# Raw Bass DLRM tower: ordering the reuse of the two one-hot column buffers on the scalar and vector engines

A Trainium2 kernel in raw Bass, reviewed for correctness before it was run.

## The reference

~~~python
import numpy as np
import jax
import jax.numpy as jnp
def _softmax(x, axis=-1):
    return jax.nn.softmax(x, axis=axis)
def _gelu(x):
    return jax.nn.gelu(x, approximate=True)
def _silu(x):
    return jax.nn.silu(x)
def _sigmoid(x):
    return jax.nn.sigmoid(x)
def _layernorm(x, axis=-1, eps=1e-05):
    m = jnp.mean(x, axis=axis, keepdims=True)
    v = jnp.var(x, axis=axis, keepdims=True)
    return (x - m) / jnp.sqrt(v + eps)
def _scatter_add(tgt, idx, src, axis=0):
    return tgt.at[idx].add(src)
def _segment_sum(src, seg, n):
    return jax.ops.segment_sum(src, seg, n)
kernel_name = 'mk_dlrm_tower_d1_rec_r8_d1968b'
def setup_inputs(seed: int=0):
    np.random.seed(seed)
    _w = jnp.asarray
    def _rec_inputs():
        import jax
        import jax.numpy as jnp
        _tk = jax.random.key(seed)
        ids = jnp.stack([jax.random.randint(jax.random.fold_in(_tk, 200 + f), (512,), 0, v, jnp.int32) for f, v in enumerate([1250, 12500, 1000, 1250, 1000, 1250, 1000, 125000, 1000, 1000, 1250, 12500, 12500, 1000, 1250, 12500, 1250, 1000, 12500, 1000, 12500, 12500, 1000, 12500, 1000, 1000])], axis=1)
        tbl_0 = 0.05 * jax.random.normal(jax.random.fold_in(_tk, 500 + 0), (1250, 128), jnp.float32)
        tbl_1 = 0.05 * jax.random.normal(jax.random.fold_in(_tk, 500 + 1), (12500, 128), jnp.float32)
        tbl_2 = 0.05 * jax.random.normal(jax.random.fold_in(_tk, 500 + 2), (1000, 128), jnp.float32)
        tbl_3 = 0.05 * jax.random.normal(jax.random.fold_in(_tk, 500 + 3), (1250, 128), jnp.float32)
        tbl_4 = 0.05 * jax.random.normal(jax.random.fold_in(_tk, 500 + 4), (1000, 128), jnp.float32)
        tbl_5 = 0.05 * jax.random.normal(jax.random.fold_in(_tk, 500 + 5), (1250, 128), jnp.float32)
        tbl_6 = 0.05 * jax.random.normal(jax.random.fold_in(_tk, 500 + 6), (1000, 128), jnp.float32)
        tbl_7 = 0.05 * jax.random.normal(jax.random.fold_in(_tk, 500 + 7), (125000, 128), jnp.float32)
        tbl_8 = 0.05 * jax.random.normal(jax.random.fold_in(_tk, 500 + 8), (1000, 128), jnp.float32)
        tbl_9 = 0.05 * jax.random.normal(jax.random.fold_in(_tk, 500 + 9), (1000, 128), jnp.float32)
        tbl_10 = 0.05 * jax.random.normal(jax.random.fold_in(_tk, 500 + 10), (1250, 128), jnp.float32)
        tbl_11 = 0.05 * jax.random.normal(jax.random.fold_in(_tk, 500 + 11), (12500, 128), jnp.float32)
        tbl_12 = 0.05 * jax.random.normal(jax.random.fold_in(_tk, 500 + 12), (12500, 128), jnp.float32)
        tbl_13 = 0.05 * jax.random.normal(jax.random.fold_in(_tk, 500 + 13), (1000, 128), jnp.float32)
        tbl_14 = 0.05 * jax.random.normal(jax.random.fold_in(_tk, 500 + 14), (1250, 128), jnp.float32)
        tbl_15 = 0.05 * jax.random.normal(jax.random.fold_in(_tk, 500 + 15), (12500, 128), jnp.float32)
        tbl_16 = 0.05 * jax.random.normal(jax.random.fold_in(_tk, 500 + 16), (1250, 128), jnp.float32)
        tbl_17 = 0.05 * jax.random.normal(jax.random.fold_in(_tk, 500 + 17), (1000, 128), jnp.float32)
        tbl_18 = 0.05 * jax.random.normal(jax.random.fold_in(_tk, 500 + 18), (12500, 128), jnp.float32)
        tbl_19 = 0.05 * jax.random.normal(jax.random.fold_in(_tk, 500 + 19), (1000, 128), jnp.float32)
        tbl_20 = 0.05 * jax.random.normal(jax.random.fold_in(_tk, 500 + 20), (12500, 128), jnp.float32)
        tbl_21 = 0.05 * jax.random.normal(jax.random.fold_in(_tk, 500 + 21), (12500, 128), jnp.float32)
        tbl_22 = 0.05 * jax.random.normal(jax.random.fold_in(_tk, 500 + 22), (1000, 128), jnp.float32)
        tbl_23 = 0.05 * jax.random.normal(jax.random.fold_in(_tk, 500 + 23), (12500, 128), jnp.float32)
        tbl_24 = 0.05 * jax.random.normal(jax.random.fold_in(_tk, 500 + 24), (1000, 128), jnp.float32)
        tbl_25 = 0.05 * jax.random.normal(jax.random.fold_in(_tk, 500 + 25), (1000, 128), jnp.float32)
        _rk = jax.random.fold_in(_tk, 7)
        r_bottom_output = -0.000520686 + 1.00062 * jax.random.normal(jax.random.fold_in(_rk, 101), (512, 128), jnp.float32)
        W_top1 = 0.0456912 * jax.random.normal(jax.random.fold_in(_tk, 801), (479, 512), jnp.float32)
        W_top2 = 0.0441942 * jax.random.normal(jax.random.fold_in(_tk, 802), (512, 256), jnp.float32)
        W_top3 = 0.0625 * jax.random.normal(jax.random.fold_in(_tk, 803), (256, 1), jnp.float32)
        b_top1 = jnp.zeros((512,), jnp.float32)
        b_top2 = jnp.zeros((256,), jnp.float32)
        return (r_bottom_output, ids, tbl_0, tbl_1, tbl_2, tbl_3, tbl_4, tbl_5, tbl_6, tbl_7, tbl_8, tbl_9, tbl_10, tbl_11, tbl_12, tbl_13, tbl_14, tbl_15, tbl_16, tbl_17, tbl_18, tbl_19, tbl_20, tbl_21, tbl_22, tbl_23, tbl_24, tbl_25, W_top1, b_top1, W_top2, b_top2, W_top3)
    r_bottom_output, ids, tbl_0, tbl_1, tbl_2, tbl_3, tbl_4, tbl_5, tbl_6, tbl_7, tbl_8, tbl_9, tbl_10, tbl_11, tbl_12, tbl_13, tbl_14, tbl_15, tbl_16, tbl_17, tbl_18, tbl_19, tbl_20, tbl_21, tbl_22, tbl_23, tbl_24, tbl_25, W_top1, b_top1, W_top2, b_top2, W_top3 = _rec_inputs()
    def _L0_rec_setup():
        import jax, jax.numpy as jnp
        import numpy as np
        NUM_FEATURES = 27
        _TRIU_I, _TRIU_J = np.triu_indices(NUM_FEATURES, k=1)
        key = jax.random.key(seed)
        k1, k2 = jax.random.split(key)
        bottom_output = jax.random.normal(k1, (2048, 128), dtype=jnp.float32)
        embeddings = jax.random.normal(k2, (2048, 26, 128), dtype=jnp.float32)
        return {'bottom_output': bottom_output, 'embeddings': embeddings}
    _L0_rec_all = _L0_rec_setup()
    _L0_rec_in = {k: v for k, v in _L0_rec_all.items() if k in ()}
    del _L0_rec_all
    return {'r_bottom_output': r_bottom_output, 'ids': ids, 'tbl_0': tbl_0, 'tbl_1': tbl_1, 'tbl_2': tbl_2, 'tbl_3': tbl_3, 'tbl_4': tbl_4, 'tbl_5': tbl_5, 'tbl_6': tbl_6, 'tbl_7': tbl_7, 'tbl_8': tbl_8, 'tbl_9': tbl_9, 'tbl_10': tbl_10, 'tbl_11': tbl_11, 'tbl_12': tbl_12, 'tbl_13': tbl_13, 'tbl_14': tbl_14, 'tbl_15': tbl_15, 'tbl_16': tbl_16, 'tbl_17': tbl_17, 'tbl_18': tbl_18, 'tbl_19': tbl_19, 'tbl_20': tbl_20, 'tbl_21': tbl_21, 'tbl_22': tbl_22, 'tbl_23': tbl_23, 'tbl_24': tbl_24, 'tbl_25': tbl_25, 'W_top1': W_top1, 'b_top1': b_top1, 'W_top2': W_top2, 'b_top2': b_top2, 'W_top3': W_top3}
def reference(r_bottom_output, ids, tbl_0, tbl_1, tbl_2, tbl_3, tbl_4, tbl_5, tbl_6, tbl_7, tbl_8, tbl_9, tbl_10, tbl_11, tbl_12, tbl_13, tbl_14, tbl_15, tbl_16, tbl_17, tbl_18, tbl_19, tbl_20, tbl_21, tbl_22, tbl_23, tbl_24, tbl_25, W_top1, b_top1, W_top2, b_top2, W_top3):
    import jax
    import jax.numpy as jnp
    def _L0_rec_ref(bottom_output, embeddings):
        import jax, jax.numpy as jnp
        import numpy as np
        NUM_FEATURES = 27
        _TRIU_I, _TRIU_J = np.triu_indices(NUM_FEATURES, k=1)
        all_emb = jnp.concatenate([bottom_output[:, None, :], embeddings], axis=1)
        gram = jnp.einsum('bfd,bgd->bfg', all_emb, all_emb)
        return gram[:, _TRIU_I, _TRIU_J]
    e = jnp.stack([tbl_0[ids[:, 0]], tbl_1[ids[:, 1]], tbl_2[ids[:, 2]], tbl_3[ids[:, 3]], tbl_4[ids[:, 4]], tbl_5[ids[:, 5]], tbl_6[ids[:, 6]], tbl_7[ids[:, 7]], tbl_8[ids[:, 8]], tbl_9[ids[:, 9]], tbl_10[ids[:, 10]], tbl_11[ids[:, 11]], tbl_12[ids[:, 12]], tbl_13[ids[:, 13]], tbl_14[ids[:, 14]], tbl_15[ids[:, 15]], tbl_16[ids[:, 16]], tbl_17[ids[:, 17]], tbl_18[ids[:, 18]], tbl_19[ids[:, 19]], tbl_20[ids[:, 20]], tbl_21[ids[:, 21]], tbl_22[ids[:, 22]], tbl_23[ids[:, 23]], tbl_24[ids[:, 24]], tbl_25[ids[:, 25]]], axis=1)
    z = _L0_rec_ref(r_bottom_output, e)
    z = z.reshape(z.shape[0], -1)
    h = jnp.concatenate([z, r_bottom_output], axis=1)
    h = jnp.maximum(h @ W_top1 + b_top1, 0.0)
    h = jnp.maximum(h @ W_top2 + b_top2, 0.0)
    y = h @ W_top3
    return y
_drawn_inputs = setup_inputs
def setup_inputs(seed=0):
    import zlib
    import numpy as np
    out = dict(_drawn_inputs(seed))
    spreads = {'b_top1': (0.0, 0.1), 'b_top2': (0.0, 0.1)}
    factors = {}
    for name, (base, spread) in spreads.items():
        noise = np.random.default_rng([zlib.crc32(name.encode()), seed]).standard_normal(out[name].shape)
        drawn = base * np.exp(spread * noise) if base else spread * noise
        out[name] = jnp.asarray(drawn.astype(out[name].dtype))
    for name, factor in factors.items():
        out[name] = (out[name] * factor).astype(out[name].dtype)
    return out
~~~

## The kernel before

This version deadlocked:

~~~text
DeadlockException: Deadlock detected!
simulate(): machine quiescent with 13 timeline(s) still parked — deadlock:
  core 0 I-1552: parked on SemWait { wait: SyncWait { sync_type: semaphore, id: 150, ant_name: Some("cols_used"), wait_mode: sem_ge_imm, wait_value: Some(1), wait_reg: None }, receive_overhead_ns: 8 }
  core 0 I-1554: parked on DeviceAcquire { device: Engine { engine: Activation, component: WAIT_STAGE }, role: OTHER, parts: DeviceParts { mask: 65535, mode: 0 } }
  core 0 I-1556: parked on DeviceAcquire { device: Engine { engine: Activation, component: WAIT_STAGE }, role: OTHER, parts: DeviceParts { mask: 65535, mode: 0 } }
  core 0 I-1558: parked on DeviceAcquire { device: Engine { engine: Activation, component: WAIT_STAGE }, role: OTHER, parts: DeviceParts { mask: 65535, mode: 0 } }
  core 0 I-1559: parked on DeviceAcquire { device: Engine { engine: Activation, component: WAIT_STAGE }, role: OTHER, parts: DeviceParts { mask: 65535, mode: 0 } }
  core 0 I-1561: parked on DeviceAcquire { device: Engine { engine: Activation, component: WAIT_STAGE }, role: OTHER, parts: DeviceParts { mask: 65535, mode: 0 } }
  core 0 I-1834: parked on SemWait { wait: SyncWait { sync_type: semaphore, id: 150, ant_name: Some("cols_used"), wait_mode: sem_ge_imm, wait_value: Some(1), wait_reg: None }, receive_overhead_ns: 7 }
  core 0 I-1836: parked on DeviceAcquire { device: Engine { engine: DVE, component: WAIT_STAGE }, role: OTHER, parts: DeviceParts { mask: 65535, mode: 0 } }
[cut]
~~~

~~~python
from contextlib import ExitStack
import concourse.bass as bass
from concourse import mybir
ALU = mybir.AluOpType
ACT = mybir.ActivationFunctionType
F32 = mybir.dt.float32
F32R = mybir.dt.float32r
I32 = mybir.dt.int32
P = 128
Q = 32
BLK = P // Q
BANK = 512
TABLES = 26
F = TABLES + 1
HALF = F // 2
PAIRS = HALF * F
CH = 3
KP = PAIRS // CH
GRP = 4
HOT_ROWS = 1000
HOT_TABLES = 9
SUB = 8
ACT_SUB = 2
RAW = 2
IDS = 3
FILL = 4
TILE_OF = [1, 0, 2, 3]
SLOT_OF = [1, 0, 1, 2]
def features(heights):
    hot = [i for i, h in enumerate(heights) if h == HOT_ROWS][:HOT_TABLES]
    cold = [i for i in range(TABLES) if i not in hot]
    return [0] + [i + 1 for i in cold] + [i + 1 for i in hot], 1 + len(cold)
def pair_order(order):
    rows = []
    for step in range(1, HALF + 1):
        for f in range(F):
            lo, hi = sorted((order[f], order[(f + step) % F]))
            rows.append(lo * F - lo * (lo + 1) // 2 + hi - lo - 1)
    return rows
def work_order(hot, groups):
    first = [("turn", 0, g) for g in range(groups)] + [("turn", 1, g) for g in range(2)]
    order = []
    for u in range(hot):
        order.append(("hot", u))
        while first and len(order) - u - 1 < (u + 1) * (groups + 2) // hot:
            order.append(first.pop(0))
    order += first
    stages = [(name, 0) for name in ("products", "pairs", "layer1", "hidden", "layer2")]
    stages += [("turn", 1, g) for g in range(2, groups)]
    later = [(name, 1) for name in ("products", "pairs", "layer1", "hidden", "layer2")]
    turns = [("turn", 2, g) for g in range(groups)]
    fill = [("hot", hot + u) for u in range(hot)]
    main = stages + later
    for i, step in enumerate(main):
        order.append(step)
        while fill and (hot - len(fill)) * len(main) < (i + 1) * hot:
            order.append(fill.pop(0))
        if i >= len(stages) and turns:
            order.append(turns.pop(0))
    order += fill + turns
    turns = [("turn", 3, g) for g in range(groups)]
    for name in ("products", "pairs", "layer1", "hidden", "layer2"):
        order.append((name, 2))
        if turns:
            order.append(turns.pop(0))
    order += turns
    order += [(name, 3) for name in ("products", "pairs", "layer1", "hidden", "layer2")]
    return order
def dlrm(nc, bottom, ids, ids_hot, tables, w_pairs, w_bottom, b1, w2, b2, w3, out):
    B, D = bottom.shape
    N1 = w_pairs.shape[1]
    N2 = w2.shape[1]
    T = B // P
    HB = B // 2
    K2 = N1 // P
    FEATS, COLD = features([t.shape[0] for t in tables])
    HOT = F - COLD
    UNITS = 2 * HOT
    GROUPS = [range(f, min(f + GRP, COLD)) for f in range(0, COLD, GRP)]
    NG = len(GROUPS)
    QB = Q // 2
    FULL = (SUB - 1) * P
    REST = HOT_ROWS - FULL
    SPAN = P * F + 8
    ORDER = work_order(HOT, NG)
    fills = [step for step in ORDER if step[0] in ("hot", "turn")]
    NTH = {step: n for n, step in enumerate(fills)}
    with ExitStack() as ctx:
        def sb(name, shape, dt=F32):
            return ctx.enter_context(nc.sbuf_tensor(name, shape, dt))
        def ps(name, shape):
            return ctx.enter_context(nc.psum_tensor(name, shape, F32))
        def sem(name):
            return ctx.enter_context(nc.semaphore(name))
        idx = sb("idx", [P, T, TABLES], I32)
        bot = sb("bot", [P, T, D])
        rows = sb("rows", [P, 2, COLD - 1, D])
        ident = sb("ident", [P, P])
        emb = sb("emb", [P, 3, SPAN])
        raw = sb("raw", [P, RAW, SUB, D])
        hot_hi = sb("hot_hi", [P, HOT, SUB, D], F32R)
        hot_lo = sb("hot_lo", [P, HOT, SUB, D], F32R)
        spread = sb("spread", [P, IDS, HB], I32)
        row_id = sb("row_id", [P, SUB])
        row_neg = sb("row_neg", [P, SUB])
        apart = sb("apart", [P, ACT_SUB, HB])
        onehot = sb("onehot", [P, 2, SUB, HB], F32R)
        gram = sb("gram", [P, F + HALF, Q])
        pairs = sb("pairs", [P, PAIRS])
        z_hi = sb("z_hi", [P, CH, P], F32R)
        z_lo = sb("z_lo", [P, CH, P], F32R)
        h1 = sb("h1", [P, N1])
        h1_hi = sb("h1_hi", [P, K2, P], F32R)
        h1_lo = sb("h1_lo", [P, K2, P], F32R)
        h2 = sb("h2", [P, N2])
        prod = sb("prod", [P, N2])
        y = sb("y", [P, T])
        wb = sb("wb", [P, N1])
        w1_hi = sb("w1_hi", [P, CH, N1], F32R)
        w1_lo = sb("w1_lo", [P, CH, N1], F32R)
        w2_hi = sb("w2_hi", [P, K2, N2], F32R)
        w2_lo = sb("w2_lo", [P, K2, N2], F32R)
        w3s = sb("w3s", [P, N2])
        b2s = sb("b2s", [1, N2])
        ones = sb("ones", [1, P])
        w1_raw = raw[:].rearrange("p r k d -> p (r k d)")[:, 0:CH * N1]
        w2_raw = raw[:].rearrange("p r k d -> p (r k d)")[:, 0:K2 * N2]
        psF = [ps(f"psF{i}", [P, BANK]) for i in range(FILL)]
        psG = ps("psG", [P, 2, BANK])
        psA = ps("psA", [P, BANK])
        psB = ps("psB", [P, BANK])
        ids_in = sem("ids_in")
        bottom_in = sem("bottom_in")
        raw_in = [sem(f"raw_in_{k}") for k in range(HOT)]
        spread_in = [sem(f"spread_in_{i}") for i in range(IDS)]
        w1_in = sem("w1_in")
        w2_in = sem("w2_in")
        wb_in = sem("wb_in")
        w3_in = sem("w3_in")
        rows_in = [[sem(f"rows_in_{s}_{g}") for g in range(NG)] for s in range(T)]
        ident_zero = sem("ident_zero")
        ident_ok = sem("ident_ok")
        ids_ok = sem("ids_ok")
        neg_ok = sem("neg_ok")
        set_ok = sem("set_ok")
        hi_ok = sem("hi_ok")
        lo_ok = sem("lo_ok")
        w_hi_ok = sem("w_hi_ok")
        w_lo_ok = sem("w_lo_ok")
        apart_ok = sem("apart_ok")
        act_cols = sem("act_cols")
        dve_cols = sem("dve_cols")
        cols_used = sem("cols_used")
        filled = sem("filled")
        emptied = sem("emptied")
        gram_ok = sem("gram_ok")
        gram_out = sem("gram_out")
        wrap_ok = sem("wrap_ok")
        pairs_ok = sem("pairs_ok")
        z_ps = sem("z_ps")
        z_hi_ok = sem("z_hi_ok")
        z_lo_ok = sem("z_lo_ok")
        h1_ps = sem("h1_ps")
        h1_ok = sem("h1_ok")
        h1t_ps = sem("h1t_ps")
        h1_hi_ok = sem("h1_hi_ok")
        h1_lo_ok = sem("h1_lo_ok")
        h2_ps = sem("h2_ps")
        h2_ok = sem("h2_ok")
        y_ok = sem("y_ok")
        y_out = sem("y_out")
        block = ctx.enter_context(nc.Block())
        @block.sync
        def _(sp):
            def load_table(k):
                if k >= RAW:
                    sp.wait_ge(lo_ok, k - RAW + 1)
                table = tables[FEATS[COLD + k] - 1]
                sp.dma_start(raw[:, k % RAW, 0:SUB - 1, :],
                             table[0:FULL, :].rearrange("(p k) d -> p k d", k=SUB - 1)).then_inc(raw_in[k], 16)
                sp.dma_start(raw[0:REST, k % RAW, SUB - 1, :], table[FULL:HOT_ROWS, :]).then_inc(raw_in[k], 16)
            def load_ids(u):
                if u >= IDS:
                    sp.wait_ge(act_cols, u - IDS + 1)
                    sp.wait_ge(dve_cols, u - IDS + 1)
                h, k = divmod(u, HOT)
                sp.dma_start(spread[:, u % IDS, :],
                             ids_hot[k:k + 1, h * HB:(h + 1) * HB].to_broadcast((P, HB))).then_inc(spread_in[u % IDS], 16)
            sp.dma_start(idx[:], ids.rearrange("(t p) f -> p t f", p=P)).then_inc(ids_in, 16)
            load_ids(0)
            load_table(0)
            load_ids(1)
            load_table(1)
            load_ids(2)
            sp.dma_start(bot[:], bottom.rearrange("(t p) d -> p t d", p=P)).then_inc(bottom_in, 16)
            for k in range(2, HOT):
                load_table(k)
                load_ids(k + 1)
            sp.wait_ge(lo_ok, HOT)
            sp.dma_start(w1_raw[0:KP, :].rearrange("p (c n) -> p c n", n=N1),
                         w_pairs.rearrange("(c k) n -> k c n", k=KP)).then_inc(w1_in, 16)
            sp.dma_start(w1_raw[KP:KP + 1, 0:N1], b1.rearrange("(a n) -> a n", a=1)).then_inc(w1_in, 16)
            sp.dma_start(wb[:], w_bottom).then_inc(wb_in, 16)
            sp.dma_start(b2s[:], b2.rearrange("(a n) -> a n", a=1)).then_inc(wb_in, 16)
            sp.dma_start(w3s[:], w3.rearrange("n a -> a n").to_broadcast((P, N2))).then_inc(w3_in, 16)
            load_ids(HOT + 1)
            sp.wait_ge(w_lo_ok, 1)
            sp.dma_start(w2_raw.rearrange("p (c n) -> p c n", n=N2),
                         w2.rearrange("(c k) n -> k c n", k=P)).then_inc(w2_in, 16)
            for u in range(HOT + 2, UNITS):
                load_ids(u)
            for s in range(T):
                t = TILE_OF[s]
                sp.wait_ge(y_ok, s + 1)
                sp.dma_start(out[t * P:(t + 1) * P, :], y[:, t:t + 1]).then_inc(y_out, 16)
            sp.wait_ge(y_out, 16 * T)
        @block.gpsimd
        def _(pool):
            nc.gpsimd.iota(row_id[:, 0:SUB - 1], [[1, SUB - 1]], base=0, channel_multiplier=SUB - 1,
                           allow_small_or_imprecise_dtypes=True).then_inc(ids_ok, 1)
            nc.gpsimd.iota(row_id[:, SUB - 1:SUB], [[1, 1]], base=FULL, channel_multiplier=1,
                           allow_small_or_imprecise_dtypes=True).then_inc(ids_ok, 1)
            nc.gpsimd.memset(ident[:], 0.0).then_inc(ident_zero, 1)
            pool.wait_ge(ident_zero, 1)
            nc.gpsimd.affine_select(out=ident[:], in_=ident[:], compare_op=ALU.not_equal, fill=1.0, base=0,
                                    pattern=[[-1, P]], channel_multiplier=1).then_inc(ident_ok, 1)
            pool.wait_ge(ids_in, 16)
            for s in range(T):
                for g, group in enumerate(GROUPS):
                    if s >= 2:
                        pool.wait_ge(filled, NTH["turn", s - 2, g] + 1)
                    for f in group:
                        if f:
                            table = FEATS[f] - 1
                            nc.gpsimd.indirect_dma_start(
                                rows[:, s % 2, f - 1, :], None, tables[table],
                                bass.IndirectOffsetOnAxis(idx[:, TILE_OF[s], table:table + 1], 0)
                            ).then_inc(rows_in[s][g], 16)
        @block.tensor
        def _(pe):
            def split_product(dst, parts, start, stop):
                (a_hi, a_lo), (b_hi, b_lo) = parts
                nc.tensor.matmul(dst, a_hi, b_hi, start=start, stop=False)
                nc.tensor.matmul(dst, a_hi, b_lo, start=False, stop=False)
                return nc.tensor.matmul(dst, a_lo, b_hi, start=False, stop=stop)
            pe.wait_ge(ident_ok, 1)
            for step in ORDER:
                name, s = step[0], step[1]
                if name in ("hot", "turn"):
                    n = NTH[step]
                    if n >= FILL:
                        pe.wait_ge(emptied, n - FILL + 1)
                if name == "hot":
                    u = s
                    h, k = divmod(u, HOT)
                    if h == 0:
                        pe.wait_ge(hi_ok, k + 1)
                        pe.wait_ge(lo_ok, k + 1)
                    pe.wait_ge(act_cols, u + 1)
                    pe.wait_ge(dve_cols, u + 1)
                    for b in range(SUB):
                        kr = P if b < SUB - 1 else REST
                        for part in (hot_hi, hot_lo):
                            last = nc.tensor.matmul(psF[n % FILL][:, 0:HB], part[0:kr, k, b, :],
                                                    onehot[0:kr, u % 2, b, :],
                                                    start=(b == 0 and part is hot_hi),
                                                    stop=(b == SUB - 1 and part is hot_lo))
                    last.then_inc(filled, 1)
                elif name == "turn":
                    g = step[2]
                    if g == 0:
                        pe.wait_ge(bottom_in, 16)
                    pe.wait_ge(rows_in[s][g], 16 * len([f for f in GROUPS[g] if f]))
                    for i, f in enumerate(GROUPS[g]):
                        src = rows[:, s % 2, f - 1, :] if f else bot[:, TILE_OF[s], :]
                        last = nc.tensor.transpose(psF[n % FILL][:, i * P:(i + 1) * P], src, ident[:])
                    last.then_inc(filled, 1)
                elif name == "products":
                    pe.wait_ge(emptied, max(NTH["turn", s, NG - 1], NTH["hot", HOT * (1 + s // 2) - 1]) + 1)
                    pe.wait_ge(set_ok, 1)
                    if s >= 1:
                        pe.wait_ge(gram_out, s)
                    slot = SLOT_OF[s]
                    for q in range(Q):
                        for j in range(BLK):
                            at = (Q * j + q) * F
                            last = nc.tensor.matmul(
                                psG[Q * j:Q * j + Q, q // QB, (q % QB) * F:(q % QB + 1) * F],
                                emb[:, slot, at:at + Q], emb[:, slot, at:at + F], start=True, stop=True)
                    last.then_inc(gram_ok, 1)
                elif name == "pairs":
                    pe.wait_ge(pairs_ok, s + 1)
                    if s >= 1:
                        pe.wait_ge(h1_lo_ok, s)
                    for m in range(CH):
                        last = nc.tensor.transpose(psA[0:KP, m * P:(m + 1) * P],
                                                   pairs[:, m * KP:(m + 1) * KP], ident[:])
                    last.then_inc(z_ps, 1)
                elif name == "layer1":
                    pe.wait_ge(z_hi_ok, s + 1)
                    pe.wait_ge(z_lo_ok, s + 1)
                    if s == 0:
                        pe.wait_ge(w_hi_ok, 1)
                        pe.wait_ge(w_lo_ok, 1)
                        pe.wait_ge(wb_in, 32)
                    else:
                        pe.wait_ge(h2_ok, s)
                    x = emb[:, SLOT_OF[s], 0:P * F].rearrange("p (b f) -> p f b", f=F)[:, 0, :]
                    nc.tensor.matmul(psB[:], x, wb[:], start=True, stop=False)
                    for m in range(CH):
                        kr = KP + (m == 0)
                        last = split_product(psB[:], ((z_hi[0:kr, m, :], z_lo[0:kr, m, :]),
                                                      (w1_hi[0:kr, m, :], w1_lo[0:kr, m, :])),
                                             False, m == CH - 1)
                    last.then_inc(h1_ps, 1)
                elif name == "hidden":
                    pe.wait_ge(h1_ok, s + 1)
                    for c in range(K2):
                        last = nc.tensor.transpose(psA[:, c * P:(c + 1) * P], h1[:, c * P:(c + 1) * P], ident[:])
                    last.then_inc(h1t_ps, 1)
                elif name == "layer2":
                    if s == 0:
                        pe.wait_ge(w_hi_ok, 2)
                        pe.wait_ge(w_lo_ok, 2)
                    nc.tensor.matmul(psB[:, 0:N2], ones[:], b2s[:], start=True, stop=False)
                    pe.wait_ge(h1_hi_ok, s + 1)
                    pe.wait_ge(h1_lo_ok, s + 1)
                    for c in range(K2):
                        last = split_product(psB[:, 0:N2], ((h1_hi[:, c, :], h1_lo[:, c, :]),
                                                            (w2_hi[:, c, :], w2_lo[:, c, :])),
                                             False, c == K2 - 1)
                    last.then_inc(h2_ps, 1)
        @block.scalar
        def _(act):
            def table_hi(k):
                act.wait_ge(raw_in[k], 32)
                nc.scalar.activation(hot_hi[:, k, 0:SUB - 1, :], raw[:, k % RAW, 0:SUB - 1, :], ACT.Copy)
                nc.scalar.activation(hot_hi[0:REST, k, SUB - 1, :], raw[0:REST, k % RAW, SUB - 1, :],
                                     ACT.Copy).then_inc(hi_ok, 1)
            def columns(u):
                act.wait_ge(spread_in[u % IDS], 16 * (u // IDS + 1))
                if u >= 1:
                    act.wait_ge(act_cols, u)
                for b in range(ACT_SUB):
                    last = nc.scalar.activation(apart[:, b, :], spread[:, u % IDS, :], ACT.Abs,
                                                bias=row_neg[:, b:b + 1])
                last.then_inc(apart_ok, 1)
                act.wait_ge(apart_ok, u + 1)
                if u >= 2:
                    act.wait_ge(cols_used, u - 1)
                nc.scalar.activation(onehot[:, u % 2, 0:ACT_SUB, :], apart[:], ACT.Relu,
                                     bias=1.0, scale=-1.0).then_inc(act_cols, 1)
            act.wait_ge(neg_ok, 1)
            columns(0)
            table_hi(0)
            for step in ORDER:
                name, s = step[0], step[1]
                if name in ("hot", "turn"):
                    if name == "hot" and s + 1 < UNITS:
                        if s + 1 < HOT:
                            table_hi(s + 1)
                        columns(s + 1)
                    n = NTH[step]
                    act.wait_ge(filled, n + 1)
                if name == "hot":
                    h, k = divmod(s, HOT)
                    if h == 1:
                        act.wait_ge(gram_ok, 1)
                    dst = emb[:, h:h + 2, 0:P * F].rearrange("p t (b f) -> p f t b", f=F)[:, COLD + k]
                    src = psF[n % FILL][:, 0:HB].rearrange("p (t b) -> p t b", b=P)
                    nc.scalar.activation(dst, src, ACT.Copy).then_inc(emptied, 1)
                elif name == "turn":
                    group = GROUPS[step[2]]
                    if s == 2:
                        act.wait_ge(gram_ok, 1)
                    dst = emb[:, SLOT_OF[s], 0:P * F].rearrange("p (b f) -> p f b", f=F)
                    src = psF[n % FILL][:, 0:len(group) * P].rearrange("p (f b) -> p f b", b=P)
                    nc.scalar.activation(dst[:, group[0]:group[-1] + 1, :], src, ACT.Copy).then_inc(emptied, 1)
                elif name == "products" and s == 0:
                    act.wait_ge(set_ok, 1)
                    act.wait_ge(w1_in, 32)
                    nc.scalar.activation(w1_hi[0:KP + 1, 0, :], w1_raw[0:KP + 1, 0:N1], ACT.Copy)
                    nc.scalar.activation(w1_hi[0:KP, 1:CH, :].rearrange("p c n -> p (c n)"),
                                         w1_raw[0:KP, N1:CH * N1], ACT.Copy).then_inc(w_hi_ok, 1)
                elif name == "pairs":
                    act.wait_ge(z_ps, s + 1)
                    if s >= 1:
                        act.wait_ge(h1_ps, s)
                    nc.scalar.activation(z_hi[0:KP].rearrange("p c b -> p (c b)"), psA[0:KP, 0:CH * P],
                                         ACT.Copy).then_inc(z_hi_ok, 1)
                    if s == 0:
                        act.wait_ge(w2_in, 16)
                        nc.scalar.activation(w2_hi[:].rearrange("p c n -> p (c n)"), w2_raw,
                                             ACT.Copy).then_inc(w_hi_ok, 1)
                elif name == "layer1":
                    act.wait_ge(h1_ps, s + 1)
                    if s >= 1:
                        act.wait_ge(h1t_ps, s)
                    nc.scalar.activation(h1[:], psB[:], ACT.Relu).then_inc(h1_ok, 1)
                elif name == "hidden":
                    act.wait_ge(h1t_ps, s + 1)
                    if s >= 1:
                        act.wait_ge(h2_ps, s)
                    nc.scalar.activation(h1_hi[:].rearrange("p c b -> p (c b)"), psA[:], ACT.Copy).then_inc(h1_hi_ok, 1)
                elif name == "layer2":
                    act.wait_ge(h2_ps, s + 1)
                    if s >= 1:
                        act.wait_ge(y_ok, s)
                    nc.scalar.activation(h2[:], psB[:, 0:N2], ACT.Relu).then_inc(h2_ok, 1)
        @block.vector
        def _(dve):
            def table_lo(k):
                dve.wait_ge(hi_ok, k + 1)
                nc.vector.tensor_tensor(hot_lo[:, k, 0:SUB - 1, :], raw[:, k % RAW, 0:SUB - 1, :],
                                        hot_hi[:, k, 0:SUB - 1, :].bitcast(F32), ALU.subtract)
                nc.vector.tensor_tensor(hot_lo[0:REST, k, SUB - 1, :], raw[0:REST, k % RAW, SUB - 1, :],
                                        hot_hi[0:REST, k, SUB - 1, :].bitcast(F32), ALU.subtract).then_inc(lo_ok, 1)
            def columns(u):
                dve.wait_ge(spread_in[u % IDS], 16 * (u // IDS + 1))
                if u >= 2:
                    dve.wait_ge(cols_used, u - 1)
                own = SUB - ACT_SUB
                src = spread[:, u % IDS, :]
                row = row_id[:, ACT_SUB:SUB]
                nc.vector.tensor_tensor(onehot[:, u % 2, ACT_SUB:SUB, :],
                                        bass.AP(src.tensor, src.offset, [list(src.ap[0]), [0, own], [1, HB]]),
                                        bass.AP(row.tensor, row.offset, [list(row.ap[0]), [1, own], [0, HB]]),
                                        ALU.is_equal).then_inc(dve_cols, 1)
            dve.wait_ge(ids_ok, 2)
            nc.vector.tensor_scalar(row_neg[:], row_id[:], -1.0, None, ALU.mult).then_inc(neg_ok, 1)
            columns(0)
            nc.vector.memset(ones[:], 1.0)
            nc.vector.memset(z_hi[:].bitcast(F32), 1.0)
            nc.vector.memset(z_lo[:].bitcast(F32), 0.0)
            nc.vector.memset(emb[:, :, P * F:SPAN], 0.0).then_inc(set_ok, 1)
            table_lo(0)
            for step in ORDER:
                name, s = step[0], step[1]
                if name == "hot" and s + 1 < UNITS:
                    columns(s + 1)
                    if s + 1 < HOT:
                        table_lo(s + 1)
                elif name == "products":
                    if s == 0:
                        dve.wait_ge(w_hi_ok, 1)
                        nc.vector.tensor_tensor(w1_lo[0:KP + 1, 0, :], w1_raw[0:KP + 1, 0:N1],
                                                w1_hi[0:KP + 1, 0, :].bitcast(F32), ALU.subtract)
                        nc.vector.tensor_tensor(w1_lo[0:KP, 1:CH, :].rearrange("p c n -> p (c n)"),
                                                w1_raw[0:KP, N1:CH * N1],
                                                w1_hi[0:KP, 1:CH, :].rearrange("p c n -> p (c n)").bitcast(F32),
                                                ALU.subtract).then_inc(w_lo_ok, 1)
                    dve.wait_ge(gram_ok, s + 1)
                    src = psG[:, :, 0:QB * F].rearrange("p c (q f) -> p f c q", f=F)
                    nc.vector.transpose(gram[:, 0:F, :], src).then_inc(gram_out, 1)
                    dve.wait_ge(gram_out, s + 1)
                    nc.vector.tensor_copy(gram[:, F:F + HALF, HALF + 1:F],
                                          gram[:, 0:HALF, HALF + 1:F]).then_inc(wrap_ok, 1)
                    dve.wait_ge(wrap_ok, s + 1)
                    if s >= 1:
                        dve.wait_ge(z_ps, s)
                    g = gram[:]
                    cyclic = bass.AP(g.tensor, g.offset + Q, [list(g.ap[0]), [Q, HALF], [Q + 1, F]])
                    nc.vector.tensor_copy(pairs[:].rearrange("p (s f) -> p s f", f=F), cyclic).then_inc(pairs_ok, 1)
                elif name == "pairs":
                    dve.wait_ge(z_hi_ok, s + 1)
                    if s >= 1:
                        dve.wait_ge(h1_ps, s)
                    nc.vector.tensor_tensor(z_lo[0:KP].rearrange("p c b -> p (c b)"), psA[0:KP, 0:CH * P],
                                            z_hi[0:KP].rearrange("p c b -> p (c b)").bitcast(F32),
                                            ALU.subtract).then_inc(z_lo_ok, 1)
                    if s == 0:
                        dve.wait_ge(w_hi_ok, 2)
                        nc.vector.tensor_tensor(w2_lo[:].rearrange("p c n -> p (c n)"), w2_raw,
                                                w2_hi[:].rearrange("p c n -> p (c n)").bitcast(F32),
                                                ALU.subtract).then_inc(w_lo_ok, 1)
                elif name == "hidden":
                    dve.wait_ge(h1_hi_ok, s + 1)
                    if s >= 1:
                        dve.wait_ge(h2_ps, s)
                    nc.vector.tensor_tensor(h1_lo[:].rearrange("p c b -> p (c b)"), psA[:],
                                            h1_hi[:].rearrange("p c b -> p (c b)").bitcast(F32),
                                            ALU.subtract).then_inc(h1_lo_ok, 1)
                elif name == "layer2":
                    dve.wait_ge(h2_ok, s + 1)
                    if s == 0:
                        dve.wait_ge(w3_in, 16)
                    t = TILE_OF[s]
                    nc.vector.tensor_tensor_reduce(prod[:], h2[:], w3s[:], 1.0, 0.0,
                                                   ALU.mult, ALU.add, y[:, t:t + 1]).then_inc(y_ok, 1)
def kernel(**inputs):
    import numpy as np
    import concourse.bacc as bacc
    from concourse.bass_utils import run_bass_kernel_spmd
    nc = bacc.Bacc("TRN2", target_bir_lowering=False, num_devices=1)
    arrays = {}
    def dram(name, array):
        arrays[name] = np.ascontiguousarray(array)
        return nc.dram_tensor(name, arrays[name].shape, mybir.dt.from_np(arrays[name].dtype),
                              kind="ExternalInput").ap()
    order, cold = features([inputs[f"tbl_{i}"].shape[0] for i in range(TABLES)])
    w1 = np.asarray(inputs["W_top1"])
    ids = np.asarray(inputs["ids"])
    args = [
        dram("bottom", inputs["r_bottom_output"]),
        dram("ids", ids),
        dram("ids_hot", ids[:, [f - 1 for f in order[cold:]]].T),
        [dram(f"tbl_{i}", inputs[f"tbl_{i}"]) for i in range(TABLES)],
        dram("w_pairs", w1[pair_order(order)]),
        dram("w_bottom", w1[PAIRS:]),
        dram("b_top1", inputs["b_top1"]),
        dram("w_top2", inputs["W_top2"]),
        dram("b_top2", inputs["b_top2"]),
        dram("w_top3", inputs["W_top3"]),
    ]
    out = nc.dram_tensor("scores", (ids.shape[0], 1), F32, kind="ExternalOutput").ap()
    dlrm(nc, *args, out)
    r = run_bass_kernel_spmd(nc, [arrays], core_ids=[0])
    return r.results[0]["scores"]
~~~

## The change

The kernel gathers nine 1000-row tables with one-hot matmuls, building the one-hot columns for each of 18 units on the scalar and vector engines in two alternating `onehot` buffers. The change drops the separate `cols_used` semaphore. Instead, both builders take the existing PSUM fill counter `filled`, at the count reached by the matmuls of unit `u - 2`, as proof that the buffer is free. `NTH` supplies that count from the shared work order.

~~~diff
--- before.py
+++ after.py
@@ -149,9 +149,8 @@
         w_lo_ok = sem("w_lo_ok")
         apart_ok = sem("apart_ok")
         act_cols = sem("act_cols")
         dve_cols = sem("dve_cols")
-        cols_used = sem("cols_used")
         filled = sem("filled")
         emptied = sem("emptied")
         gram_ok = sem("gram_ok")
         gram_out = sem("gram_out")
@@ -346,9 +345,9 @@
                                                 bias=row_neg[:, b:b + 1])
                 last.then_inc(apart_ok, 1)
                 act.wait_ge(apart_ok, u + 1)
                 if u >= 2:
-                    act.wait_ge(cols_used, u - 1)
+                    act.wait_ge(filled, NTH["hot", u - 2] + 1)
                 nc.scalar.activation(onehot[:, u % 2, 0:ACT_SUB, :], apart[:], ACT.Relu,
                                      bias=1.0, scale=-1.0).then_inc(act_cols, 1)
             act.wait_ge(neg_ok, 1)
             columns(0)
@@ -417,9 +416,9 @@
                                         hot_hi[0:REST, k, SUB - 1, :].bitcast(F32), ALU.subtract).then_inc(lo_ok, 1)
             def columns(u):
                 dve.wait_ge(spread_in[u % IDS], 16 * (u // IDS + 1))
                 if u >= 2:
-                    dve.wait_ge(cols_used, u - 1)
+                    dve.wait_ge(filled, NTH["hot", u - 2] + 1)
                 own = SUB - ACT_SUB
                 src = spread[:, u % IDS, :]
                 row = row_id[:, ACT_SUB:SUB]
                 nc.vector.tensor_tensor(onehot[:, u % 2, ACT_SUB:SUB, :],
~~~

## The check

The check is the build for the chip, then a run in the instruction-level simulator with its race detector on. The run must end, and the outputs must be finite and agree with the reference within bounds. The ways it can end:

A. it passes
B. a data race: two accesses to the same memory (SBUF, PSUM or DRAM) that nothing orders, a PSUM bank conflict among them
C. a semaphore race: a wait that different increments can meet, or an increment or clear that is not ordered with a wait and can change what the wait sees
D. deadlock or hang: instructions wait on each other for ever, whether the build finds the cycle, the simulator stops, or the run times out
E. NaN or inf turns up in an output or on the way
F. wrong values: finite, but they differ from the reference by more than the check allows
G. a read of memory that was never written or still holds another tile's data, or an access out of bounds
H. the build refuses the kernel: no space, an operand or instruction that the hardware rules do not allow, or a check of the builder such as low-precision accumulation
I. the chip stops the program with an error

## The review, before the run

**The changed waits.** No line in the tensor block increments `cols_used`, which explains the parked waits in the old log. The new wait is `filled >= NTH["hot", u - 2] + 1`. Only the tensor engine raises `filled`, once per hot or turn step, in `ORDER`.

Expanding `work_order(9, 5)` gives h0, h1, t00, h2, t01, h3, t02, h4, h5, t03, h6, t04, h7, t10, h8, t11 (numbers 0 to 15). Next come products 0, h9 (16), pairs 0, h10 (17), layer1 0, h11 (18), and so on to t34 (37). Every hot unit 0 to 17 has an `NTH` entry. The increment sits on the last of the unit's matmuls, so its `onehot` reads are finished.

**Deadlock.** `columns(u)` runs at step hot `u - 1`.
- The scalar engine has already waited for hot `u - 2` there.
- The vector engine's wait needs PE hot `u - 2`, which needs `dve_cols >= u - 1`, produced two hot steps earlier.
- PE's `emptied >= n - 3` always names an earlier scalar step.

The SP order was also followed.
- `load_ids(10)` is issued before `sp.wait_ge(w_lo_ok, 1)`, so `columns(10)` at h9 finds its 64 counts.
- `w2_in` follows `w_lo_ok`, which the vector engine raises before it waits for `gram_ok`.
- `load_ids(11)` follows the w2 load and needs only nine column sets.

No cycle was found.

**Semaphores.** `spread_in` is reused every third unit. The next DMA waits on `act_cols` and `dve_cols`, both raised after the matching waits. `raw_in`, `w1_in`, `wb_in` and `rows_in` take several DMAs but are waited on only at their full totals. The two iotas raise `ids_ok` to 2 and the wait is for 2.

**SBUF reuse.**
- `raw`: reload waits on `lo_ok`, which follows `hi_ok`.
- `rows`: the pool waits for the turn of `s - 2`.
- `apart`: guarded by `act_cols` and `apart_ok`.
- `gram`: products s+1 on PE follows pairs s, which waited for `pairs_ok`.
- `prod`: `h2_ok` follows `y_ok`.
- `z_hi`, `z_lo`, `h1`, `h1_hi`, `h1_lo`, `h2`: each has its back wait.
- Same-engine reads after writes carry semaphores, one of the cures that the Trainium skill's "VectorE: DVE Perf Modes" names.

**emb.** Products wait for `emptied` of 15, 24, 33 and 38. These cover the hot units and turns of their slots. Slot 1 is rewritten after `gram_ok >= 1`. The turn (2, 0) write of feature 0 follows the scalar engine's `h1_ps` wait at layer1 0.

The least trusted place is the scalar write of h10 into slot 1, feature 19. It is not ordered against PE's layer1 0 read of slot 1, feature 0. Both step by 27 elements, with offsets 19 and 0, so no byte is shared. Only a detector that compares whole ranges would object.

**PSUM.** Four `psF`, two `psG`, one `psA` and one `psB` bank make eight. `psF` is recycled after `emptied`, `psG` after `gram_out`, `psA` after `h1_lo_ok` or the z waits, and `psB` after `h1_ok` or `h2_ok`. The vector engine reads `psA` only after the scalar engine's `z_hi_ok` or `h1_hi_ok`. The repeated `start=True` in `psG` clears bits and not data (the Trainium skill, "PSUM — Partial Sum Buffer"), and no group there accumulates.

**Layout and unwritten reads.** The widest `emb` read ends at 3429 + 32 = 3461 of 3464, and the tail is zeroed. Wrapped gram reads use columns 14 to 26, exactly those copied. Pair rows match `pair_order`. Row 117 of `z_hi` is 1 and of `z_lo` is 0, against `b1` in `w1_raw`. The last table chunk uses 104 rows throughout.

**Numerics.** The one-hot values are exact. The hi/lo split drops only the lo-by-lo product. The gram and the bottom product stay fp32.

**Build.** The previous version built, and only waits and one semaphore differ.

Chances: A 0.83, B 0.06, C 0.02, D 0.03, E 0.01, F 0.03, G 0.01, H 0.01, I 0.00.

Forecast: A

## The result

The version passed the check.

## Why

**What the two runs decide.** The earlier version parked on `cols_used` at value 1. That value is `u - 1` for `u = 2`, so the parked calls are `columns(2)`, which both builder blocks make inside step hot 1. No increment of `cols_used` stands anywhere in the printed code, so the wait had no holder. The diff replaces only those two waits and removes the semaphore, and the new version ran to the end.

**Reuse of `onehot`.** Buffer `u % 2` is rewritten by `columns(u)` and was last read by the matmuls of hot `u - 2`. Those matmuls end in `last.then_inc(filled, 1)`. Both builders now wait with `wait_ge(filled, NTH["hot", u - 2] + 1)`. Only the tensor engine raises `filled`, once per hot or turn step and in `ORDER`, so the count names one step exactly.

The shared counter makes the number delicate. `ORDER` starts h0, h1, t00, h2, t01, h3, so h2 is fill 3 and `columns(4)` waits for 4. Keeping the old number, `u - 1`, would give 3, which t00 already reaches. The vector engine could then rewrite `onehot` buffer 0 while h2's matmuls read it. Leaving out the `+ 1` would free buffer 1 for `columns(3)` before h1 had finished. Neither slip was run.

The two waits do not carry equal weight. In every hot and turn step the scalar engine also passes `act.wait_ge(filled, n + 1)`. When it calls `columns(u)` in step hot `u - 1`, it has therefore already seen hot `u - 2`. The vector block has no other wait on `filled`. For `u` from 2 to 9 none of its other waits implies that hot `u - 2` is done, so there the new wait is the one that protects its six chunks. Some later units are also ordered by other waits: `columns(10)`, for example, follows the wait on `gram_ok` in products 0.

**No new cycle.** In each builder's code, `columns(u)` stands in step hot `u - 1`. The tensor step that it waits for is hot `u - 2`, which needs `act_cols` and `dve_cols` at `u - 1`. Those come from `columns(u - 2)`, called two hot steps earlier. Waiting for hot `u` instead would close a cycle, since hot `u` needs `columns(u)`; that was not run.

**PSUM reuse.** `pe.wait_ge(emptied, n - FILL + 1)` guards the four `psF` banks. The scalar engine alone raises `emptied`, in `ORDER`.

**`emb` slot 1.** The second half's hot writes sit behind `act.wait_ge(gram_ok, 1)`. Turn (2, 0) rewrites feature 0 only after the scalar engine's `act.wait_ge(h1_ps, s + 1)` at layer1 0. The h10 write has no order against the layer1 0 read, but it touches feature 19 where the read touches feature 0, both at step 27. They share no bytes, and the detector reported nothing.

**Numbers.** The hot gather and the layer products with `w1` and `w2` use a hi part and a remainder. The outputs met the bounds.

**What is not settled.** The pass does not show the margin of the numerical check. Beyond pairs such as the h10 pair, it does not show how the detector treats interleaved disjoint ranges. It does not show whether the scalar engine's copy of the wait is needed; the code order says it is redundant.

## On a chip

A simulator pass leaves open how the F32R rounding and the hi/lo products behave on silicon; nothing shown settles that. The Trainium skill's "PSUM — Partial Sum Buffer" says that two engines in one bank and quadrant at once raise an error and can give wrong data, so the `psF`, `psA`, `psB` and `psG` hand-offs, ordered by semaphores in the code, still rest on that ordering under real timing.

## The review in hindsight

The forecast was right. The deciding step was to ask who raises the semaphore that the new waits name: "Only the tensor engine raises `filled`, once per hot or turn step, in `ORDER`." Expanding `work_order(9, 5)` into fill numbers then tied each wait to one unit's last matmul. The deadlock check compared the step in which `columns(u)` is called with the step that it waits for, which is what a passing run needs.

The review put least trust in the h10 write into slot 1. It closed that point by element offsets, and the run agrees.

One gap is real but small. The review noted that the scalar engine has already waited for hot `u - 2`, but did not conclude that for `u` from 2 to 9 the vector engine's new wait carries that engine's protection alone. It also did not test the tempting wrong number: `u - 1` on `filled` would have been met by t00 at `columns(4)`. That would have shown why `NTH` is necessary, rather than only that it is correct.

## What to carry to other kernels

When a wait moves from a dedicated semaphore to a shared counter, check that all its increments come in one fixed order, expand that order and recompute the value; the old count stays right only where no other increment can come before the one awaited. Check each waiting engine separately, because one may already be ordered by its own earlier waits while another depends on the new line alone. For every semaphore that is waited on, find the increment: the first version here stopped because there was none.
